# A change to a kernel

A Trainium2 kernel in Tile for eight cores. Each change is traced through the code before it is run; then its result is given, and at the end why.

## The inputs

From the reference program:

~~~python
kernel_name = 'mk_adj_resnorm_d1_adj_r2_8bceb8'
_drawn_inputs = setup_float32
def setup_float32(seed: int=0):
    np.random.seed(seed)
    _w = jnp.asarray
    def _rec_inputs():
        import jax
        import jax.numpy as jnp
        _gk = jax.random.key(0)
        x = -0.0004039 + 1 * jax.random.normal(jax.random.fold_in(_gk, 1), (32, 256, 384), jnp.float32)
        _a = jax.random.bernoulli(jax.random.fold_in(_gk, 2), 0.0625, (32, 256, 256))
        _af = _a.astype(jnp.float32)
        adj = _af
        return (x, adj)
    x, adj = _rec_inputs()
    def _L0_gnn_setup():
        import jax, jax.numpy as jnp
        import numpy as np
        B, S, H, L = (32, 256, 384, 2)
        def _layer_norm(z, a, b, eps=0.001):
            mu = jnp.mean(z, axis=-1, keepdims=True)
            sigma = jnp.std(z, axis=-1, keepdims=True, ddof=1)
            return (z - mu) / (sigma + eps) * a + b
        key = jax.random.key(0)
        ks = jax.random.split(key, 6)
        hidden_state = jax.random.normal(ks[0], (B, S, H), dtype=jnp.float32)
        adjacency_matrix = (jax.random.uniform(ks[1], (B, S, S)) < 0.2).astype(jnp.float32)
        W_left = 0.05 * jax.random.normal(ks[2], (L, H, H), dtype=jnp.float32)
        W_right = 0.05 * jax.random.normal(ks[3], (L, H, H), dtype=jnp.float32)
        W_lin = 0.05 * jax.random.normal(ks[4], (L, H, H), dtype=jnp.float32)
        b_lin = jnp.zeros((L, H), dtype=jnp.float32)
        ln_a = jnp.ones((L, H), dtype=jnp.float32)
        ln_b = jnp.zeros((L, H), dtype=jnp.float32)
        return {'hidden_state': hidden_state, 'adjacency_matrix': adjacency_matrix, 'W_left': W_left, 'W_right': W_right, 'W_lin': W_lin, 'b_lin': b_lin, 'ln_a': ln_a, 'ln_b': ln_b}
    _L0_gnn_all = _L0_gnn_setup()
    _L0_gnn_in = {k: v for k, v in _L0_gnn_all.items() if k in ('W_left', 'W_right', 'W_lin', 'b_lin', 'ln_a', 'ln_b')}
    del _L0_gnn_all
    return {'x': x, 'adj': adj, 'L0_gnn_W_left': _L0_gnn_in['W_left'], 'L0_gnn_W_right': _L0_gnn_in['W_right'], 'L0_gnn_W_lin': _L0_gnn_in['W_lin'], 'L0_gnn_b_lin': _L0_gnn_in['b_lin'], 'L0_gnn_ln_a': _L0_gnn_in['ln_a'], 'L0_gnn_ln_b': _L0_gnn_in['ln_b']}
def setup_float32(seed=0):
    import zlib
    import numpy as np
    out = dict(_drawn_inputs(seed))
    spreads = {'L0_gnn_b_lin': (0.0, 0.1), 'L0_gnn_ln_a': (1.0, 0.2), 'L0_gnn_ln_b': (0.0, 0.1)}
    factors = {}
    for name, (base, spread) in spreads.items():
        noise = np.random.default_rng([zlib.crc32(name.encode()), seed]).standard_normal(out[name].shape)
        drawn = base * np.exp(spread * noise) if base else spread * noise
        out[name] = jnp.asarray(drawn.astype(out[name].dtype))
    for name, factor in factors.items():
        out[name] = (out[name] * factor).astype(out[name].dtype)
    return out
def setup_inputs():
    return {k: jnp.asarray(v).astype(jnp.bfloat16) for k, v in setup_float32(0).items()}
~~~

## The kernel

This version passes the check below.

~~~python
from concourse import bass, mybir
from concourse.libnrt import PhysicalAddress, get_dma_mask_from_physical, logical_to_physical_core_id
BF = mybir.dt.bfloat16
F32 = mybir.dt.float32
ALU = mybir.AluOpType
ACTF = mybir.ActivationFunctionType
NB, S, H, L = 4, 256, 384, 2
KH = H // 128
KS = S // 128
RN = float(H - 1) ** 0.5
def input_shard_spec():
    ax = ("core_a", "core_b", "hbm")
    return {"x": (ax, None, None), "adj": (ax, None, None)}
class Kernel:
    def __init__(self, tc, ins, outs):
        self.tc, self.nc, self.ins, self.out = tc, tc.nc, ins, outs[0]
    def consts(self):
        nc, cp = self.nc, self.const
        self.warm = cp.tile([128, 512], BF, name="warm")
        nc.vector.memset(self.warm[:], 0.0)
        self.ident = cp.tile([128, 128], BF, name="ident")
        nc.gpsimd.memset(self.ident[:], 0.0)
        nc.gpsimd.affine_select(
            out=self.ident[:], in_=self.ident[:], compare_op=ALU.not_equal, fill=1.0,
            base=0, pattern=[[-1, 128]], channel_multiplier=1,
        )
        self.half = cp.tile([128, 2, KS], F32, name="half")
        nc.gpsimd.memset(self.half[:, 0, :], 0.5)
        nc.gpsimd.memset(self.half[:, 1, :], -0.5)
        self.hl = [cp.tile([128, KS, H + 1], BF, name=f"hl{i}") for i in range(3)]
        for t in self.hl:
            nc.gpsimd.memset(t[:, :, H : H + 1], 1.0)
    def warm_up(self, n):
        nc = self.nc
        ps = self.psP.tile([128, 512], F32, name="psw", tag="p")
        for _ in range(n):
            nc.tensor.matmul(ps[:], lhsT=self.warm[:, :128], rhs=self.warm[:], start=True, stop=True)
    def load_x(self, b, eng):
        t = self.const.tile([128, KS, H], BF, name=f"x{b}")
        eng.dma_start(out=t[:], in_=self.ins["x"][b].rearrange("(t p) h -> p t h", p=128))
        self.x[b] = t
    def load_adj(self, b, eng):
        t = self.const.tile([128, KS, S], BF, name=f"adj{b}")
        eng.dma_start(out=t[:], in_=self.ins["adj"][b].rearrange("(t p) j -> p t j", p=128))
        self.adj[b] = t
    def load_w(self, name, l, eng):
        t = self.const.tile([128, KH, H], BF, name=f"{name}{l}")
        eng.dma_start(out=t[:], in_=self.ins[f"L0_gnn_{name}"][l].rearrange("(k p) h -> p k h", p=128))
        self.w[name, l] = t
    def load_row(self, name, l, eng):
        t = self.const.tile([128, H], BF, name=f"row_{name}{l}")
        eng.dma_start(out=t[:], in_=self.ins[f"L0_gnn_{name}"][l : l + 1, :].to_broadcast([128, H]))
        return t
    def load_ab0(self, eng):
        self.ab0_raw = self.const.tile([128, 2, KH], BF, name="ab0_raw")
        with self.nc.allow_non_contiguous_dma(reason="per-partition layernorm parameters"):
            for q, n in enumerate(("ln_a", "ln_b")):
                eng.dma_start(out=self.ab0_raw[:, q, :], in_=self.ins[f"L0_gnn_{n}"][0].rearrange("(k p) -> p k", p=128))
    def prep_blin(self, l):
        nc, cp = self.nc, self.const
        mean = cp.tile([128, 1], F32, name=f"bmean{l}")
        nc.vector.reduce_sum(mean[:], self.blin_raw[l][:], axis=mybir.AxisListType.X)
        nc.vector.tensor_scalar(mean[:], mean[:], 1.0 / H, None, op0=ALU.mult)
        self.blin[l] = cp.tile([128, H], BF, name=f"blin{l}")
        nc.vector.tensor_scalar(self.blin[l][:], self.blin_raw[l][:], mean[:], None, op0=ALU.subtract)
    def prep_ab0(self):
        nc = self.nc
        self.ab0 = self.const.tile([128, 2, KH], F32, name="ab0")
        nc.vector.tensor_copy(self.ab0[:, 1, :], self.ab0_raw[:, 1, :])
        nc.vector.tensor_scalar(self.ab0[:, 0, :], self.ab0_raw[:, 0, :], RN, None, op0=ALU.mult)
    def wlin_pe(self, l):
        nc, cp = self.nc, self.const
        wt = cp.tile([128, KH, H], BF, name=f"wlt_raw{l}")
        sums = cp.tile([128, KH], F32, name=f"wsum{l}")
        for h in range(KH):
            ps = self.psP.tile([128, H], BF, name="pswl", tag="p")
            for o in range(KH):
                nc.tensor.transpose(ps[:, bass.ts(o, 128)], self.w["W_lin", l][:, o, bass.ts(h, 128)], self.ident[:])
            nc.scalar.activation(wt[:, h, :], ps[:], ACTF.Copy, accum_out=sums[:, h : h + 1])
        self.wraw[l] = wt, sums
    def wlin_center(self, l):
        nc = self.nc
        wt, sums = self.wraw[l]
        wc = self.const.tile([128, KH, H], BF, name=f"wlt{l}")
        nc.vector.tensor_scalar(sums[:], sums[:], 1.0 / H, None, op0=ALU.mult)
        for h in range(KH):
            nc.vector.tensor_scalar(wc[:, h, :], wt[:, h, :], sums[:, h : h + 1], None, op0=ALU.subtract)
        self.wlt[l] = wc
    def x_pe(self, b):
        nc = self.nc
        ps = self.psP.tile([128, KH, S], BF, name="psx", tag="p")
        for k in range(KH):
            for t in range(KS):
                nc.tensor.transpose(ps[:, k, bass.ts(t, 128)], self.x[b][:, t, bass.ts(k, 128)], self.ident[:])
        hT = self.work.tile([128, KH, S], BF, name="hT", tag="hT", bufs=5)
        nc.vector.tensor_copy(hT[:], ps[:])
        self.hT[b] = hT
    def adj_pe(self, b):
        nc = self.nc
        adj = self.adj[b]
        ps = self.psP.tile([128, KS, S], BF, name="psa", tag="p")
        for j in range(KS):
            for i in range(KS):
                nc.tensor.transpose(ps[:, j, bass.ts(i, 128)], adj[:, i, bass.ts(j, 128)], self.ident[:])
        adjT = self.const.tile([128, KS, S], BF, name=f"adjT{b}")
        nc.scalar.copy(adjT[:], ps[:])
        m = self.const.tile([128, 6, 128], BF, name=f"mask{b}")
        adj_f = adj[:].rearrange("p t (u c) -> p (t u) c", u=2)
        adjT_f = adjT[:].rearrange("p t (u c) -> p (t u) c", u=2)
        nc.gpsimd.affine_select(
            out=m[:, 0::4, :], in_=adj_f[:, 0::3, :], compare_op=ALU.is_ge, fill=0.0,
            base=-1, pattern=[[0, 2], [1, 128]], channel_multiplier=-1,
        )
        nc.gpsimd.tensor_copy(m[:, 2, :], adj_f[:, 1, :])
        nc.gpsimd.affine_select(
            out=m[:, 1::4, :], in_=adjT_f[:, 0::3, :], compare_op=ALU.is_ge, fill=0.0,
            base=0, pattern=[[0, 2], [-1, 128]], channel_multiplier=1,
        )
        nc.gpsimd.tensor_copy(m[:, 3, :], adjT_f[:, 2, :])
        self.adjT[b], self.mask[b] = adjT, m
    def proj(self, q, mid=None):
        nc = self.nc
        l = q // NB
        hT = self.hT[q]
        pT = self.work.tile([128, KH, 4, 128], BF, name="pT", tag="pT", bufs=2)
        ps = [self.psP.tile([128, 2, 2, 128], F32, name="psp", tag="p") for _ in range(KH)]
        groups = [(h, w) for h in range(KH) for w in range(2)]
        if q == 0:
            groups.sort(key=lambda g: g[1])
        for h, w in groups:
            for o in range(KH):
                nc.tensor.matmul(
                    ps[h][:, :, w, :], lhsT=self.w[("W_right", "W_left")[w], l][:, o, bass.ts(h, 128)],
                    rhs=hT[:, o, :].rearrange("p (t c) -> p t c", t=2), start=(o == 0), stop=(o == KH - 1),
                )
            if w == 1:
                if h == 2 and mid:
                    mid()
                nc.scalar.copy(pT[:, h, :, :], ps[h][:].rearrange("p t q c -> p (t q) c"))
        self.pT[q] = pT
    def hlin(self, q, t):
        nc = self.nc
        l = q // NB
        hl = self.hl[q % 3]
        ps = self.psP.tile([128, 512], F32, name="psh", tag="p")
        for k in range(KH):
            nc.tensor.matmul(
                ps[:, :H], lhsT=self.hT[q][:, k, bass.ts(t, 128)], rhs=self.wlt[l][:, k, :],
                start=(k == 0), stop=(k == KH - 1),
            )
        return lambda: nc.vector.tensor_tensor(hl[:, t, :H], ps[:, :H], self.blin[l][:], op=ALU.add)
    def scores_pe(self, q):
        nc = self.nc
        hT, pT = self.hT[q], self.pT[q]
        ps = self.psU.tile([128, KS, 512], F32, name="psu", tag="u")
        um = self.work.tile([128, 6, 128], BF, name="um", tag="um", bufs=2)
        for j in range(KS):
            for k in range(KH):
                nc.tensor.matmul(
                    ps[:, j, :H], lhsT=hT[:, k, bass.ts(j, 128)],
                    rhs=pT[:, k, j : j + 3, :].rearrange("p c n -> p (c n)"),
                    start=(k == 0), stop=(k == KH - 1),
                )
            nc.vector.tensor_tensor(
                um[:, 3 * j : 3 * j + 3, :], ps[:, j, :H].rearrange("p (c n) -> p c n", n=128),
                self.mask[q % NB][:, 3 * j : 3 * j + 3, :], op=ALU.mult,
            )
        nc.vector.tensor_tensor(um[:, 1:5:3, :], um[:, 0:5:4, :], um[:, 1:6:4, :], op=ALU.add)
        self.um[q] = um
    def exp(self, q, eng):
        nc = self.nc
        e = self.work.tile([128, 4, 128], BF, name="e", tag="e", bufs=2)
        d = self.work.tile([128, KS, S], BF, name="d", tag="d", bufs=3)
        nc.scalar.activation(e[:], self.um[q][:, 1:5, :], ACTF.Exp, scale=float(H) ** -0.5)
        eng.tensor_tensor(
            d[:].rearrange("p j i -> p (j i)"), e[:].rearrange("p c n -> p (c n)"),
            self.adjT[q % NB][:].rearrange("p j i -> p (j i)"), op=ALU.mult,
        )
        self.d[q] = d
    def ctx_pe(self, q):
        nc = self.nc
        d, hl = self.d[q], self.hl[q % 3]
        ps = self.psC.tile([128, KS, 512], F32, name="psc", tag="c")
        for t in range(KS):
            for j in range(KS):
                nc.tensor.matmul(ps[:, t, : H + 1], lhsT=d[:, j, bass.ts(t, 128)], rhs=hl[:, j, :], start=(j == 0), stop=(j == KS - 1))
        self.c[q] = ps
    def stats1(self, q):
        nc = self.nc
        ps = self.c[q]
        st = self.small.tile([128, 5, KS], F32, name="st", tag="st", bufs=4)
        nc.vector.tensor_scalar(st[:, 0, :], ps[:, :, H : H + 1].rearrange("p t o -> p (t o)"), 1e-10, None, op0=ALU.add)
        nc.vector.reciprocal(st[:, 1, :], st[:, 0, :])
        for t in range(KS):
            junk = self.work.tile([128, H], BF, name="junk", tag="junk", bufs=2)
            nc.scalar.activation(junk[:], ps[:, t, :H], ACTF.Square, scale=st[:, 1, t : t + 1], accum_out=st[:, 2, t : t + 1])
        self.st[q] = st
    def stats_pow(self, q):
        st = self.st[q]
        self.nc.gpsimd.tensor_tensor(st[:, 3, :], st[:, 2, :], self.half[:, 0, :], op=ALU.pow)
    def stats2(self, q):
        nc, st = self.nc, self.st[q]
        nc.vector.scalar_tensor_tensor(st[:, 3, :], st[:, 3, :], 1e-3 * RN, st[:, 0, :], op0=ALU.add, op1=ALU.mult)
        nc.vector.reciprocal(st[:, 4, :], st[:, 3, :])
    def scale(self, q, eng):
        nc, ps, st = self.nc, self.c[q], self.st[q]
        z = self.work.tile([128, KS, H], BF, name="z", tag="z", bufs=3)
        for t in range(KS):
            if eng[t] is nc.scalar:
                nc.scalar.activation(z[:, t, :], ps[:, t, :H], ACTF.Copy, scale=st[:, 4, t : t + 1])
            else:
                nc.vector.tensor_scalar(z[:, t, :], ps[:, t, :H], st[:, 4, t : t + 1], None, op0=ALU.mult)
        self.z[q] = z
    def next_h(self, q):
        nc, z = self.nc, self.z[q]
        zp = self.psP.tile([128, KH, S], BF, name="psz", tag="p")
        hT = self.work.tile([128, KH, S], BF, name="hT", tag="hT", bufs=5)
        for k in range(KH):
            for t in range(KS):
                nc.tensor.transpose(zp[:, k, bass.ts(t, 128)], z[:, t, bass.ts(k, 128)], self.ident[:])
        for k in range(KH):
            nc.scalar.activation(hT[:, k, :], zp[:, k, :], ACTF.Relu, scale=self.ab0[:, 0, k : k + 1], bias=self.ab0[:, 1, k : k + 1])
        self.hT[q + NB] = hT
    def fin_a(self, q, ts):
        nc, z = self.nc, self.z[q]
        n = len(ts)
        zz = z[:, ts[0] : ts[0] + n, :].rearrange("p t h -> p (t h)")
        nc.vector.tensor_tensor(zz, zz, self.a1[:, : n * H], op=ALU.mult)
        nc.vector.tensor_tensor(zz, zz, self.b1[:, : n * H], op=ALU.add)
    def fin_b(self, q, ts):
        nc, z, b = self.nc, self.z[q], q % NB
        n = len(ts)
        if q not in self.fs:
            self.fs[q] = (
                self.small.tile([128, KS, 6], F32, name="bs", tag="bs", bufs=3),
                self.small.tile([128, KS, 2], F32, name="mv", tag="mv", bufs=3),
                self.small.tile([128, KS], F32, name="rs", tag="rs", bufs=3),
            )
        bs, mv, rs = self.fs[q]
        zz = z[:, ts[0] : ts[0] + n, :].rearrange("p t h -> p (t h)")
        xx = self.x[b][:, ts[0] : ts[0] + n, :].rearrange("p t h -> p (t h)")
        nc.vector.tensor_scalar(zz, zz, 0.0, None, op0=ALU.max)
        nc.vector.tensor_tensor(zz, zz, xx, op=ALU.add)
        for t in ts:
            nc.vector.bn_stats(bs[:, t, :], z[:, t, :])
            nc.vector.bn_aggr(mv[:, t, :], bs[:, t, :])
        sl = slice(ts[0], ts[0] + n)
        nc.vector.tensor_scalar(rs[:, sl], mv[:, sl, 1], 1e-5, None, op0=ALU.add)
        nc.gpsimd.tensor_tensor(rs[:, sl], rs[:, sl], self.half[:, 1, sl], op=ALU.pow)
    def fin_c(self, q, ts, eng):
        z, b = self.z[q], q % NB
        bs, mv, rs = self.fs[q]
        for t in ts:
            eng.tensor_scalar(self.mine[b][:, t, :], z[:, t, :], mv[:, t, 0:1], rs[:, t : t + 1], op0=ALU.subtract, op1=ALU.mult)
    def run(self):
        tc, nc = self.tc, self.nc
        ET = mybir.EngineType
        with (
            tc.sbuf_pool(name="const", bufs=1) as self.const,
            tc.sbuf_pool(name="work", bufs=2) as self.work,
            tc.sbuf_pool(name="small", bufs=3) as self.small,
            tc.psum_pool(name="psP", bufs=4) as self.psP,
            tc.psum_pool(name="psU", bufs=1) as self.psU,
            tc.psum_pool(name="psC", bufs=1) as self.psC,
        ):
            self.every = self.const.tile([128, NB, 8, KS * H], BF, name="every")
            self.mine = [self.const.tile([128, KS, H], BF, name=f"mine{b}") for b in range(NB)]
            self.w, self.wlt, self.wraw, self.x, self.adj, self.blin = {}, {}, {}, {}, {}, {}
            self.hT, self.pT, self.um, self.d, self.c, self.st, self.z, self.fs = ({} for _ in range(8))
            self.adjT, self.mask = {}, {}
            with tc.collective(replica_groups=[list(range(8))], shared_outs=[self.every[:]], sems=NB + 1) as self.cc:
                with tc.manual_schedule(engines={ET.PE, ET.DVE, ET.Activation, ET.Pool}):
                    self.load()
                    self.pipeline()
    def load(self):
        nc = self.nc
        sp, act = nc.sync, nc.scalar
        self.load_x(0, sp)
        self.load_w("W_right", 0, act)
        self.load_w("W_left", 0, sp)
        self.load_w("W_lin", 0, act)
        self.consts()
        self.load_adj(0, sp)
        self.load_x(1, sp)
        self.blin_raw = [self.load_row("b_lin", 0, sp), None]
        self.load_adj(1, sp)
        self.load_x(2, sp)
        self.load_w("W_lin", 1, sp)
        self.load_adj(2, sp)
        self.load_ab0(sp)
        self.load_x(3, sp)
        self.load_adj(3, sp)
        self.load_w("W_right", 1, sp)
        self.load_w("W_left", 1, sp)
        self.blin_raw[1] = self.load_row("b_lin", 1, sp)
        self.a1_raw = self.load_row("ln_a", 1, sp)
        self.b1_raw = self.load_row("ln_b", 1, sp)
    def prep_ab1(self):
        nc = self.nc
        self.a1 = self.const.tile([128, KS * H], BF, name="a1")
        self.b1 = self.const.tile([128, KS * H], BF, name="b1")
        for t in range(KS):
            nc.vector.tensor_scalar(self.a1[:, bass.ts(t, H)], self.a1_raw[:], RN, None, op0=ALU.mult)
            nc.vector.tensor_copy(self.b1[:, bass.ts(t, H)], self.b1_raw[:])
    def pipeline(self):
        nc = self.nc
        dve, act, pool = nc.vector, nc.scalar, nc.gpsimd
        nq = NB * L
        both = [0, 1]
        self.warm_up(6)
        self.x_pe(0)
        for q in range(nq):
            l1 = q - 2 >= NB
            if q >= 1:
                self.scores_pe(q - 1)
            if q >= 2:
                self.stats_pow(q - 2)
                self.stats2(q - 2)
            if q >= 1:
                self.exp(q - 1, pool)
            if l1:
                self.proj(q, lambda: self.scale(q - 2, [act, act]))
            else:
                self.proj(q)
                if q >= 2:
                    self.scale(q - 2, [dve, dve])
            if q - 3 >= NB:
                self.fin_b(q - 3, both)
                self.fin_c(q - 3, both, pool)
                self.send(q - 3 - NB, both, q - 3 - NB)
            if q == 0:
                self.wlin_pe(0)
                self.adj_pe(0)
                self.x_pe(1)
                self.wlin_center(0)
                self.prep_blin(0)
            elif q < NB:
                self.adj_pe(q)
            if q < nq - 1:
                for t in both:
                    self.hlin(q, t)()
                if 0 < q < NB - 1:
                    self.x_pe(q + 1)
                if 0 <= q - 2 < NB:
                    self.next_h(q - 2)
                if q >= 1:
                    self.ctx_pe(q - 1)
                if l1:
                    self.fin_a(q - 2, both)
                if q >= 1:
                    self.stats1(q - 1)
                if q == 1:
                    self.wlin_pe(1)
                    self.wlin_center(1)
                    self.prep_ab0()
                if q == 3:
                    self.prep_blin(1)
                    self.prep_ab1()
            else:
                ev = self.hlin(q, 0)
                ev()
                self.scores_pe(q)
                ev = self.hlin(q, 1)
                ev()
                self.ctx_pe(q - 1)
                self.exp(q, dve)
                self.fin_a(q - 2, both)
                self.stats1(q - 1)
                self.ctx_pe(q)
        self.fin_b(nq - 3, both)
        self.fin_c(nq - 3, both, pool)
        self.stats_pow(nq - 2)
        self.stats2(nq - 2)
        self.scale(nq - 2, [dve, act])
        self.send(NB - 3, both, NB - 3)
        self.stats1(nq - 1)
        self.stats_pow(nq - 1)
        self.fin_a(nq - 2, both)
        self.stats2(nq - 1)
        self.scale(nq - 1, [act, act])
        self.fin_b(nq - 2, both)
        self.fin_c(nq - 2, both, dve)
        self.fin_a(nq - 1, [0])
        self.fin_b(nq - 1, [0])
        self.fin_a(nq - 1, [1])
        self.fin_c(nq - 1, [0], dve)
        self.fin_b(nq - 1, [1])
        self.send(NB - 2, both, NB - 2)
        self.send(NB - 1, [0], NB - 1)
        self.fin_c(nq - 1, [1], dve)
        self.send(NB - 1, [1], NB)
    def send(self, b, ts, sem):
        tc, nc, cc = self.tc, self.nc, self.cc
        ET = mybir.EngineType
        lo, hi = ts[0] * H, (ts[-1] + 1) * H
        src = self.mine[b][:].rearrange("p t h -> p (t h)")[:, lo:hi]
        for arm in tc.SwitchCoreId([ET.Pool, ET.SP], n=128):
            r = arm.logical % 8
            root = logical_to_physical_core_id(arm.logical - r, arm.node_id_4)
            if r:
                pa = PhysicalAddress.from_phys(root, node_id=arm.node_id_4)
                cc.remote_dma(
                    self.every[:, b, r, lo:hi], src, remote_sem=cc.sems[sem], pid=pa.pnc, routing_id=pa.rid,
                    dma_engine_mask=get_dma_mask_from_physical(arm.pa.phys, root),
                )
            else:
                cc.wait_entry_barrier(synchronizes=[])
                n = 0
                for k in range(1, 8):
                    phys = logical_to_physical_core_id(arm.logical + k, arm.node_id_4)
                    n += get_dma_mask_from_physical(phys, root).bit_count()
                rows = self.out.rearrange("(r b) (t p) h -> b p r t h", b=NB, p=128)
                nc.sync.dma_start(out=rows[b, :, 0, ts[0] : ts[-1] + 1, :], in_=self.mine[b][:, ts[0] : ts[-1] + 1, :])
                cc.wait_inc(cc.sems[sem], n, acquire=[self.every[:, b, :, lo:hi]])
                for t in ts:
                    nc.sync.dma_start(out=rows[b, :, 1:8, t, :], in_=self.every[:, b, 1:8, bass.ts(t, H)])
def kernel(tc, ins, outs):
    Kernel(tc, ins, outs).run()
~~~

## The check

Each version is built for the chip and then run in the instruction-level simulator with its race detector on. The run must end, and the outputs must be finite and agree with the reference within bounds. A version can fail by a data race, a semaphore race, a deadlock, NaN or inf, wrong values, a read of memory that it has not written, or a refusal by the build. The simulator fills memory that was never written with NaN and refuses most reads of bytes that still belong to an earlier tile. Tile gives a tile its slot at its first write; tiles of one tag take their slots in the order in which the code first writes them, while other ready work may be reordered; a deadlock over slots is found when the kernel is built.

## Change 1, to the kernel above

~~~diff
--- before.py
+++ after.py
@@ -68,23 +68,28 @@
         self.ab0 = self.const.tile([128, 2, KH], F32, name="ab0")
         nc.vector.tensor_copy(self.ab0[:, 1, :], self.ab0_raw[:, 1, :])
         nc.vector.tensor_scalar(self.ab0[:, 0, :], self.ab0_raw[:, 0, :], RN, None, op0=ALU.mult)
-    def wlin_pe(self, l):
-        nc, cp = self.nc, self.const
-        wt = cp.tile([128, KH, H], BF, name=f"wlt_raw{l}")
-        sums = cp.tile([128, KH], F32, name=f"wsum{l}")
+    def wlin(self, l):
+        nc = self.nc
+        w = self.w["W_lin", l]
+        wc = self.const.tile([128, KH, H], BF, name=f"wlt{l}")
+        mean = self.const.tile([128, KH], F32, name=f"wmean{l}")
+        pool, tag = (self.psC, "c") if l == 0 else (self.psP, "p")
+        pm = pool.tile([128, KH], F32, name="pswm", tag=tag)
         for h in range(KH):
-            ps = self.psP.tile([128, H], BF, name="pswl", tag="p")
             for o in range(KH):
-                nc.tensor.transpose(ps[:, bass.ts(o, 128)], self.w["W_lin", l][:, o, bass.ts(h, 128)], self.ident[:])
-            nc.scalar.activation(wt[:, h, :], ps[:], ACTF.Copy, accum_out=sums[:, h : h + 1])
-        self.wraw[l] = wt, sums
-    def wlin_center(self, l):
-        nc = self.nc
-        wt, sums = self.wraw[l]
-        wc = self.const.tile([128, KH, H], BF, name=f"wlt{l}")
-        nc.vector.tensor_scalar(sums[:], sums[:], 1.0 / H, None, op0=ALU.mult)
+                nc.tensor.matmul(
+                    pm[:, h : h + 1], lhsT=w[:, o, bass.ts(h, 128)], rhs=self.hl[0][:, 0, H : H + 1],
+                    start=(o == 0), stop=(o == KH - 1),
+                )
+        nc.vector.tensor_scalar(mean[:], pm[:], 1.0 / H, None, op0=ALU.mult)
         for h in range(KH):
-            nc.vector.tensor_scalar(wc[:, h, :], wt[:, h, :], sums[:, h : h + 1], None, op0=ALU.subtract)
+            if h < 2:
+                ps = self.psU.tile([128, H], BF, name="pswl", tag="u")
+            else:
+                ps = pool.tile([128, H], BF, name="pswl", tag=tag)
+            for o in range(KH):
+                nc.tensor.transpose(ps[:, bass.ts(o, 128)], w[:, o, bass.ts(h, 128)], self.ident[:])
+            nc.vector.tensor_scalar(wc[:, h, :], ps[:], mean[:, h : h + 1], None, op0=ALU.subtract)
         self.wlt[l] = wc
     def x_pe(self, b):
         nc = self.nc
@@ -103,7 +108,7 @@
             for i in range(KS):
                 nc.tensor.transpose(ps[:, j, bass.ts(i, 128)], adj[:, i, bass.ts(j, 128)], self.ident[:])
         adjT = self.const.tile([128, KS, S], BF, name=f"adjT{b}")
-        nc.scalar.copy(adjT[:], ps[:])
+        nc.vector.tensor_copy(adjT[:], ps[:])
         m = self.const.tile([128, 6, 128], BF, name=f"mask{b}")
         adj_f = adj[:].rearrange("p t (u c) -> p (t u) c", u=2)
         adjT_f = adjT[:].rearrange("p t (u c) -> p (t u) c", u=2)
@@ -136,7 +141,11 @@
             if w == 1:
                 if h == 2 and mid:
                     mid()
-                nc.scalar.copy(pT[:, h, :, :], ps[h][:].rearrange("p t q c -> p (t q) c"))
+                src = ps[h][:].rearrange("p t q c -> p (t q) c")
+                if q == 0 and h == 1:
+                    nc.vector.tensor_copy(pT[:, h, :, :], src)
+                else:
+                    nc.scalar.copy(pT[:, h, :, :], src)
         self.pT[q] = pT
     def hlin(self, q, t):
         nc = self.nc
@@ -152,17 +161,17 @@
     def scores_pe(self, q):
         nc = self.nc
         hT, pT = self.hT[q], self.pT[q]
-        ps = self.psU.tile([128, KS, 512], F32, name="psu", tag="u")
         um = self.work.tile([128, 6, 128], BF, name="um", tag="um", bufs=2)
         for j in range(KS):
+            ps = self.psU.tile([128, 512], F32, name="psu", tag="u")
             for k in range(KH):
                 nc.tensor.matmul(
-                    ps[:, j, :H], lhsT=hT[:, k, bass.ts(j, 128)],
+                    ps[:, :H], lhsT=hT[:, k, bass.ts(j, 128)],
                     rhs=pT[:, k, j : j + 3, :].rearrange("p c n -> p (c n)"),
                     start=(k == 0), stop=(k == KH - 1),
                 )
             nc.vector.tensor_tensor(
-                um[:, 3 * j : 3 * j + 3, :], ps[:, j, :H].rearrange("p (c n) -> p c n", n=128),
+                um[:, 3 * j : 3 * j + 3, :], ps[:, :H].rearrange("p (c n) -> p c n", n=128),
                 self.mask[q % NB][:, 3 * j : 3 * j + 3, :], op=ALU.mult,
             )
         nc.vector.tensor_tensor(um[:, 1:5:3, :], um[:, 0:5:4, :], um[:, 1:6:4, :], op=ALU.add)
@@ -180,20 +189,22 @@
     def ctx_pe(self, q):
         nc = self.nc
         d, hl = self.d[q], self.hl[q % 3]
-        ps = self.psC.tile([128, KS, 512], F32, name="psc", tag="c")
+        ps = []
         for t in range(KS):
+            ps.append(self.psC.tile([128, 512], F32, name="psc", tag="c"))
             for j in range(KS):
-                nc.tensor.matmul(ps[:, t, : H + 1], lhsT=d[:, j, bass.ts(t, 128)], rhs=hl[:, j, :], start=(j == 0), stop=(j == KS - 1))
+                nc.tensor.matmul(ps[t][:, : H + 1], lhsT=d[:, j, bass.ts(t, 128)], rhs=hl[:, j, :], start=(j == 0), stop=(j == KS - 1))
         self.c[q] = ps
     def stats1(self, q):
         nc = self.nc
         ps = self.c[q]
         st = self.small.tile([128, 5, KS], F32, name="st", tag="st", bufs=4)
-        nc.vector.tensor_scalar(st[:, 0, :], ps[:, :, H : H + 1].rearrange("p t o -> p (t o)"), 1e-10, None, op0=ALU.add)
+        for t in range(KS):
+            nc.vector.tensor_scalar(st[:, 0, t : t + 1], ps[t][:, H : H + 1], 1e-10, None, op0=ALU.add)
         nc.vector.reciprocal(st[:, 1, :], st[:, 0, :])
         for t in range(KS):
             junk = self.work.tile([128, H], BF, name="junk", tag="junk", bufs=2)
-            nc.scalar.activation(junk[:], ps[:, t, :H], ACTF.Square, scale=st[:, 1, t : t + 1], accum_out=st[:, 2, t : t + 1])
+            nc.scalar.activation(junk[:], ps[t][:, :H], ACTF.Square, scale=st[:, 1, t : t + 1], accum_out=st[:, 2, t : t + 1])
         self.st[q] = st
     def stats_pow(self, q):
         st = self.st[q]
@@ -207,9 +218,9 @@
         z = self.work.tile([128, KS, H], BF, name="z", tag="z", bufs=3)
         for t in range(KS):
             if eng[t] is nc.scalar:
-                nc.scalar.activation(z[:, t, :], ps[:, t, :H], ACTF.Copy, scale=st[:, 4, t : t + 1])
-            else:
-                nc.vector.tensor_scalar(z[:, t, :], ps[:, t, :H], st[:, 4, t : t + 1], None, op0=ALU.mult)
+                nc.scalar.activation(z[:, t, :], ps[t][:, :H], ACTF.Copy, scale=st[:, 4, t : t + 1])
+            else:
+                nc.vector.tensor_scalar(z[:, t, :], ps[t][:, :H], st[:, 4, t : t + 1], None, op0=ALU.mult)
         self.z[q] = z
     def next_h(self, q):
         nc, z = self.nc, self.z[q]
@@ -221,37 +232,44 @@
         for k in range(KH):
             nc.scalar.activation(hT[:, k, :], zp[:, k, :], ACTF.Relu, scale=self.ab0[:, 0, k : k + 1], bias=self.ab0[:, 1, k : k + 1])
         self.hT[q + NB] = hT
-    def fin_a(self, q, ts):
+    def fin_a(self, q, ts, eng):
         nc, z = self.nc, self.z[q]
-        n = len(ts)
-        zz = z[:, ts[0] : ts[0] + n, :].rearrange("p t h -> p (t h)")
-        nc.vector.tensor_tensor(zz, zz, self.a1[:, : n * H], op=ALU.mult)
-        nc.vector.tensor_tensor(zz, zz, self.b1[:, : n * H], op=ALU.add)
+        for t in ts:
+            nc.vector.tensor_tensor(z[:, t, :], z[:, t, :], self.a1[:], op=ALU.mult)
+        for t in ts:
+            eng.tensor_tensor(z[:, t, :], z[:, t, :], self.b1[:], op=ALU.add)
     def fin_b(self, q, ts):
         nc, z, b = self.nc, self.z[q], q % NB
-        n = len(ts)
         if q not in self.fs:
             self.fs[q] = (
                 self.small.tile([128, KS, 6], F32, name="bs", tag="bs", bufs=3),
                 self.small.tile([128, KS, 2], F32, name="mv", tag="mv", bufs=3),
-                self.small.tile([128, KS], F32, name="rs", tag="rs", bufs=3),
+                self.small.tile([128, 2, KS], F32, name="rs", tag="rs", bufs=3),
             )
         bs, mv, rs = self.fs[q]
-        zz = z[:, ts[0] : ts[0] + n, :].rearrange("p t h -> p (t h)")
-        xx = self.x[b][:, ts[0] : ts[0] + n, :].rearrange("p t h -> p (t h)")
-        nc.vector.tensor_scalar(zz, zz, 0.0, None, op0=ALU.max)
-        nc.vector.tensor_tensor(zz, zz, xx, op=ALU.add)
+        sl = slice(ts[0], ts[-1] + 1)
+        for t in ts:
+            nc.vector.tensor_scalar(z[:, t, :], z[:, t, :], 0.0, None, op0=ALU.max)
+        for t in ts:
+            nc.vector.tensor_tensor(z[:, t, :], z[:, t, :], self.x[b][:, t, :], op=ALU.add)
         for t in ts:
             nc.vector.bn_stats(bs[:, t, :], z[:, t, :])
+        for t in ts:
             nc.vector.bn_aggr(mv[:, t, :], bs[:, t, :])
-        sl = slice(ts[0], ts[0] + n)
-        nc.vector.tensor_scalar(rs[:, sl], mv[:, sl, 1], 1e-5, None, op0=ALU.add)
-        nc.gpsimd.tensor_tensor(rs[:, sl], rs[:, sl], self.half[:, 1, sl], op=ALU.pow)
+        nc.vector.tensor_scalar(rs[:, 0, sl], mv[:, sl, 1], 1e-5, None, op0=ALU.add)
+        nc.gpsimd.tensor_tensor(rs[:, 0, sl], rs[:, 0, sl], self.half[:, 1, sl], op=ALU.pow)
     def fin_c(self, q, ts, eng):
-        z, b = self.z[q], q % NB
+        nc, z, b = self.nc, self.z[q], q % NB
         bs, mv, rs = self.fs[q]
-        for t in ts:
-            eng.tensor_scalar(self.mine[b][:, t, :], z[:, t, :], mv[:, t, 0:1], rs[:, t : t + 1], op0=ALU.subtract, op1=ALU.mult)
+        sl = slice(ts[0], ts[-1] + 1)
+        if eng is nc.scalar:
+            nc.vector.scalar_tensor_tensor(rs[:, 1, sl], mv[:, sl, 0], -1.0, rs[:, 0, sl], op0=ALU.mult, op1=ALU.mult)
+        for t in ts:
+            o = self.mine[b][:, t, :]
+            if eng is nc.scalar:
+                nc.scalar.activation(o, z[:, t, :], ACTF.Identity, scale=rs[:, 0, t : t + 1], bias=rs[:, 1, t : t + 1])
+            else:
+                nc.vector.tensor_scalar(o, z[:, t, :], mv[:, t, 0:1], rs[:, 0, t : t + 1], op0=ALU.subtract, op1=ALU.mult)
     def run(self):
         tc, nc = self.tc, self.nc
         ET = mybir.EngineType
@@ -260,12 +278,12 @@
             tc.sbuf_pool(name="work", bufs=2) as self.work,
             tc.sbuf_pool(name="small", bufs=3) as self.small,
             tc.psum_pool(name="psP", bufs=4) as self.psP,
-            tc.psum_pool(name="psU", bufs=1) as self.psU,
-            tc.psum_pool(name="psC", bufs=1) as self.psC,
+            tc.psum_pool(name="psU", bufs=2) as self.psU,
+            tc.psum_pool(name="psC", bufs=2) as self.psC,
         ):
             self.every = self.const.tile([128, NB, 8, KS * H], BF, name="every")
             self.mine = [self.const.tile([128, KS, H], BF, name=f"mine{b}") for b in range(NB)]
-            self.w, self.wlt, self.wraw, self.x, self.adj, self.blin = {}, {}, {}, {}, {}, {}
+            self.w, self.wlt, self.x, self.adj, self.blin = {}, {}, {}, {}, {}
             self.hT, self.pT, self.um, self.d, self.c, self.st, self.z, self.fs = ({} for _ in range(8))
             self.adjT, self.mask = {}, {}
             with tc.collective(replica_groups=[list(range(8))], shared_outs=[self.every[:]], sems=NB + 1) as self.cc:
@@ -296,28 +314,32 @@
         self.a1_raw = self.load_row("ln_a", 1, sp)
         self.b1_raw = self.load_row("ln_b", 1, sp)
     def prep_ab1(self):
-        nc = self.nc
-        self.a1 = self.const.tile([128, KS * H], BF, name="a1")
-        self.b1 = self.const.tile([128, KS * H], BF, name="b1")
-        for t in range(KS):
-            nc.vector.tensor_scalar(self.a1[:, bass.ts(t, H)], self.a1_raw[:], RN, None, op0=ALU.mult)
-            nc.vector.tensor_copy(self.b1[:, bass.ts(t, H)], self.b1_raw[:])
+        self.a1 = self.const.tile([128, H], BF, name="a1")
+        self.b1 = self.b1_raw
+        self.nc.vector.tensor_scalar(self.a1[:], self.a1_raw[:], RN, None, op0=ALU.mult)
     def pipeline(self):
         nc = self.nc
         dve, act, pool = nc.vector, nc.scalar, nc.gpsimd
         nq = NB * L
         both = [0, 1]
-        self.warm_up(6)
+        self.warm_up(4)
         self.x_pe(0)
-        for q in range(nq):
+        self.warm_up(1)
+        self.proj(0)
+        self.wlin(0)
+        self.adj_pe(0)
+        self.x_pe(1)
+        self.prep_blin(0)
+        for q in range(1, nq):
             l1 = q - 2 >= NB
-            if q >= 1:
-                self.scores_pe(q - 1)
+            self.scores_pe(q - 1)
             if q >= 2:
                 self.stats_pow(q - 2)
                 self.stats2(q - 2)
-            if q >= 1:
-                self.exp(q - 1, pool)
+            self.exp(q - 1, pool)
+            if q == 1:
+                for t in both:
+                    self.hlin(0, t)()
             if l1:
                 self.proj(q, lambda: self.scale(q - 2, [act, act]))
             else:
@@ -326,66 +348,56 @@
                     self.scale(q - 2, [dve, dve])
             if q - 3 >= NB:
                 self.fin_b(q - 3, both)
-                self.fin_c(q - 3, both, pool)
-                self.send(q - 3 - NB, both, q - 3 - NB)
-            if q == 0:
-                self.wlin_pe(0)
-                self.adj_pe(0)
-                self.x_pe(1)
-                self.wlin_center(0)
-                self.prep_blin(0)
-            elif q < NB:
+                self.fin_c(q - 3, both, act)
+            if q < NB:
                 self.adj_pe(q)
             if q < nq - 1:
                 for t in both:
                     self.hlin(q, t)()
-                if 0 < q < NB - 1:
+                if q < NB - 1:
                     self.x_pe(q + 1)
                 if 0 <= q - 2 < NB:
                     self.next_h(q - 2)
-                if q >= 1:
-                    self.ctx_pe(q - 1)
+                self.ctx_pe(q - 1)
                 if l1:
-                    self.fin_a(q - 2, both)
-                if q >= 1:
-                    self.stats1(q - 1)
+                    self.fin_a(q - 2, both, pool)
+                self.stats1(q - 1)
+                if q - 3 >= NB:
+                    self.send(q - 3 - NB, both, q - 3 - NB)
                 if q == 1:
-                    self.wlin_pe(1)
-                    self.wlin_center(1)
+                    self.wlin(1)
                     self.prep_ab0()
                 if q == 3:
                     self.prep_blin(1)
                     self.prep_ab1()
             else:
-                ev = self.hlin(q, 0)
-                ev()
+                self.hlin(q, 0)()
                 self.scores_pe(q)
-                ev = self.hlin(q, 1)
-                ev()
+                self.hlin(q, 1)()
                 self.ctx_pe(q - 1)
+                self.fin_a(q - 2, both, pool)
                 self.exp(q, dve)
-                self.fin_a(q - 2, both)
                 self.stats1(q - 1)
                 self.ctx_pe(q)
-        self.fin_b(nq - 3, both)
-        self.fin_c(nq - 3, both, pool)
+        self.send(NB - 4, both, NB - 4)
         self.stats_pow(nq - 2)
         self.stats2(nq - 2)
-        self.scale(nq - 2, [dve, act])
-        self.send(NB - 3, both, NB - 3)
+        self.scale(nq - 2, [act, act])
         self.stats1(nq - 1)
+        self.fin_b(nq - 3, both)
+        self.fin_c(nq - 3, both, act)
         self.stats_pow(nq - 1)
-        self.fin_a(nq - 2, both)
         self.stats2(nq - 1)
         self.scale(nq - 1, [act, act])
+        self.send(NB - 3, both, NB - 3)
+        self.fin_a(nq - 2, both, dve)
         self.fin_b(nq - 2, both)
-        self.fin_c(nq - 2, both, dve)
-        self.fin_a(nq - 1, [0])
+        self.fin_a(nq - 1, both, dve)
+        self.fin_c(nq - 2, both, act)
         self.fin_b(nq - 1, [0])
-        self.fin_a(nq - 1, [1])
-        self.fin_c(nq - 1, [0], dve)
         self.fin_b(nq - 1, [1])
         self.send(NB - 2, both, NB - 2)
+        self.fin_c(nq - 1, [0], dve)
         self.send(NB - 1, [0], NB - 1)
         self.fin_c(nq - 1, [1], dve)
         self.send(NB - 1, [1], NB)
~~~

### Trace

1. Diff in order.
- `wlin_pe`/`wlin_center` become `wlin(l)`: `pm` [128,3] F32 and `pswl` [128,384] BF in tags c, u, p; new const `mean`; rhs is the ones column of `hl[0]`.
- `adj_pe`: the `adjT` copy moves to DVE. `proj`: the q=0, h=1 copy moves to DVE.
- `scores_pe`, `ctx_pe`, `stats1`, `scale`: two-bank tiles become two one-bank tiles. `psU`, `psC` get `bufs=2`.
- `fin_a`: per t, add on `eng`. `fin_b`: `rs` is [128,2,KS]. `fin_c`: an Activation form.
- `prep_ab1`: `a1` is [128,H], `b1` is `b1_raw`.
- `pipeline`: q=0 peeled, `hlin(0)` moved into q=1, sends moved, tail reordered.

2. PSUM total. `psP` 4 banks, `psU` 2×1, `psC` 2×1, which is 8 of 8. The largest tiles are [128,512] F32 = 2048 bytes, one bank. `pswl` is 768 bytes and `pm` 12 bytes. It fits exactly.

3. `wlin` values. `pm[:, h : h + 1]` sums `w[o,h]` times ones over o = 0..2, so partition p holds the sum over output features of column h·128+p. The old code summed the same row of the transpose. Who writes the ones? `consts` memsets `t[:, :, H : H + 1]` on GpSimd for all `hl`, called inside `load()` before `pipeline()`. `hlin` writes only `:H`, so the column also survives for `wlin(1)`.

4. Does the `start` of column 1 destroy column 0 of `pm`? The Trainium skill's PSUM page says the flag clears written bits of the bank, not data, and the groups here run one after another, each closed before the next opens. DVE then reads three finished sums. The subtract reads a BF transpose in PSUM with an F32 [128,1] scalar from SBUF; one PSUM input, SBUF output, legal.

5. Slots in `wlin(0)`: `pm`→c0, h=0→u0, h=1→u1, h=2→c1. No slot needs a release during the call. `scores_pe(0)` takes u0, u1 after the DVE subtracts, which are earlier on DVE. `ctx_pe(0)` takes c0, c1 likewise. In `wlin(1)`: `pm` and h=2 use p, h=0,1 use u after the multiplies of `scores_pe(0)`. `scores_pe(1)` in q=2 waits on subtracts already queued. No cycle.

6. Tag p at the start: psw, psx, psw, then psp0, psp1, psp2 in the sorted order w=0 for h=0,1,2. Six tiles share four slots, so psp1 and psp2 need two of the three tiles before psp0 released: the warm tiles need only their matmuls done; psx needs the DVE copy, queued before. All six groups fit in three banks.

7. First use of names. `proj(0)` needs `hT[0]` from `x_pe(0)`. `scores_pe(0)` in q=1 needs `pT[0]`, `mask[0]`: both written before the loop. `hlin(0,t)` needs `wlt[0]`, `blin[0]`: `wlin(0)` and `prep_blin(0)` precede. `next_h(0)` in q=2 needs `ab0`, prepared in q=1. `hlin(4)` needs `wlt[1]` (q=1) and `blin[1]` (q=3). `fin_a(4)` in q=6 needs `a1` (q=3). No name of the removed `wraw` remains.

8. Rotating SBUF. `hT` has five slots: hT[5] in q=3 reuses hT[0], whose readers end in q=1, delayed `hlin(0)` included. hT[7] in q=5 reuses hT[2], read last by `scores_pe(2)` in q=3. `hl[q % 3]`: `hlin(3)` overwrites `hl[0]` after `ctx_pe(0)`. z[7] reuses z[4]; its last reader is `fin_c(4)` in q=7, ahead of `scale(7)` on Activation. `fs[7]` reuses the slots of `fs[4]`, also finished there.

9. Tag c over the loop. `ctx_pe(q-1)` needs both halves of q-2 released by `stats1(q-2)` and `scale(q-2)`. In q=2 `scale(0)` on DVE precedes; in q=6 `scale(4)` runs as `mid` on Activation within `proj(6)`. DVE and Activation reads of one bank are ordered by the bank tracking of the tensor; different t now lie in different banks.

10. Tail: `ctx_pe(7)` stands in the code before `scale(6)`. Does PE wait for ever? c0, c1 hold ctx 6. Activation order: exp 7, Square 6, scale 6, Square 7. DVE: exp multiply 7, first part of stats1 6, stats2 6, then stats1 7. Pool: fin_a 5 adds, send 0, pow 6. None before scale 6 reads ctx 7, and PE has nothing after `ctx_pe(7)`. No slot cycle among these queues.

11. `send(0)` now stands between `ctx_pe(7)` and `scale(6)`. Could its switch block need `ctx_pe(7)` scheduled first? The switch names only Pool and SP, and its data is `mine[0]`, written by `fin_c(4)` on Activation before exp 7. From the printed lines PE is not part of it. How the builder schedules a switch block against a PE instruction still awaiting a slot is not printed; no guess is made.

12. `fin_c` on Activation. `rs[:, 1, sl]` = mean·(−1)·rstd is written by DVE after the Pool power of `rs[:, 0, sl]`; Identity gives z·rstd − mean·rstd, the same normalisation. For `fin_c(4)` DVE waits for Pool: Pool's earlier work is pow 5 and the exp 6 multiply, whose inputs come from earlier DVE and Activation work. No cycle. For the DVE form, `rs[:, 1]` is neither written nor read.

13. `fin_a` on Pool: SBUF only, so legal there. `fin_a(5)` adds end before `fin_b(5)` reads z, a tracked dependency. In the tail `fin_a(6)`, `fin_b(6)`, `fin_a(7)`, `fin_c(6)`, `fin_b(7)` touch separate z tiles. `bn_aggr` after both `bn_stats` is only a reorder.

14. Sends: b=0 sem 0 once after the loop (the in-loop send needs q≥7 inside `q < nq - 1`, so never runs), b=1 sem 1, b=2 sem 2, b=3 halves sems 3 and 4. Each comes after its `fin_c`, once each; five semaphores as declared. The count `n` and `acquire` are unchanged.

15. Weighing: values, names, slots and banks all close. The riskiest new access is the one-bank reuse of tag c by `ctx_pe(7)` while `send(0)` sits before its release; it closes by `self.scale(nq - 2, [act, act])` standing ahead of `self.stats1(nq - 1)` on Activation. The forecast is a pass, with a build-time deadlock as the remaining doubt.

Verdict before the run: it passes the check (chance of passing: 77 in 100).

### Result

The version passed the check.

## Why change 1 passed

A near version deadlocked:

~~~text
concourse.bass_interp.DeadlockException: Deadlock detected!
Tile pswm_370 (needed by I-371, InstMatmult from kernel.py::79) is waiting for a slot of tag 'c' of pool 'psC' (bufs=2); all of that tag's slots are held by psc_354, psc_357.
If the tiles on a line above must be live at the same time, raise bufs= for their tag or give some of them another tag.
Core 0, ins I-372, InstMatmult from kernel.py::79 deadlocked waiting for instruction I-371, InstMatmult from kernel.py::79 to start in instruction I-372
Core 0, ins I-373, InstMatmult from kernel.py::79 deadlocked waiting for instruction I-372, InstMatmult from kernel.py::79 to start in instruction I-373
~~~

From that version to this one:

~~~diff
--- before.py
+++ after.py
@@ -74,5 +74,6 @@
         wc = self.const.tile([128, KH, H], BF, name=f"wlt{l}")
         mean = self.const.tile([128, KH], F32, name=f"wmean{l}")
-        pm = self.psC.tile([128, KH], F32, name="pswm", tag="c")
+        pool, tag = (self.psC, "c") if l == 0 else (self.psP, "p")
+        pm = pool.tile([128, KH], F32, name="pswm", tag=tag)
         for h in range(KH):
             for o in range(KH):
@@ -86,5 +87,5 @@
                 ps = self.psU.tile([128, H], BF, name="pswl", tag="u")
             else:
-                ps = self.psC.tile([128, H], BF, name="pswl", tag="c")
+                ps = pool.tile([128, H], BF, name="pswl", tag=tag)
             for o in range(KH):
                 nc.tensor.transpose(ps[:, bass.ts(o, 128)], w[:, o, bass.ts(h, 128)], self.ident[:])
~~~

The place most likely to break is tag `c` when `wlin(1)` runs in q=1. By then `ctx_pe(0)` has taken both `psC` slots for its two `psc` tiles. Their last readers are the reads in `scale(0)`, which the code issues in q=2, after `wlin(1)`. In the near version `pm` was always `self.psC.tile(..., tag="c")`. The message says exactly this: `pswm_370` waits for a slot of tag `c`, all held by `psc_354`, `psc_357`. PE is in order under the manual schedule, so the matmul of `wlin(1)` stands ahead of `scores_pe(1)`, while DVE's work from `wlin(1)` stands ahead of `scale(0)`. Neither can move.

The line that keeps the passing version right is `pool, tag = (self.psC, "c") if l == 0 else (self.psP, "p")`. For `l == 0` no `psc` tile exists yet, so `pm` and the third `pswl` take the two free slots and DVE frees them before `ctx_pe(0)`. For `l == 1` they use tag `p`, whose earlier tiles are released by copies and `hlin` adds already issued in q=1.

The deciding rule, from the message and the statement on slots under "The check", is that a tile's first write waits for a slot of its tag. The slot frees only after its holder's last access, here the reads in `scale(0)`.

On a chip. No chip run of this version is shown, and a pass in the simulator leaves that open.

The trace in hindsight. The forecast was right. Step 5 decided it: it puts `pm` and the third `pswl` of `wlin(1)` on tag `p`, though it does not say that both `c` slots are held then by the tiles of `ctx_pe(0)` until `scale(0)`. Step 15 ranks the risk elsewhere, at `ctx_pe(7)`; that one closes as its step 10 describes.

Step 8 says of z[7] "its last reader is `fin_c(4)` in q=7, ahead of `scale(7)` on Activation"; `bufs=3` and `z` for q=4 support it.

Step 11 left the unprinted builder behaviour for switch blocks open; the pass settles that `send(0)` before `scale(6)` builds and ends in the simulator. Step 13 is false as worded where it says that the five tail calls "touch separate z tiles": `fin_a(6)`, `fin_b(6)` and `fin_c(6)` share z[6], and `fin_a(7)` and `fin_b(7)` share z[7], so only the calls of different q are separate, and those of one q are ordered by their tracked dependencies.

To carry over. When a helper called for several layers borrows a PSUM tag, check each call for which tiles hold the tag's slots then, and whether their last readers are issued before or after the call on in-order engines.
